# A change to a kernel

A Trainium2 kernel in Tile for eight cores. Each change is traced through the code before it is run; then its result is given, and at the end why.

## The inputs

From the reference program:

~~~python
kernel_name = 'mk_decoder_postln_d1_seqx_r8_51a411'
~~~

The reference program's inputs, by name, type and shape, before any split over the cores:

~~~text
x: bfloat16 [4, 256, 256]
ctx_512: bfloat16 [4, 256, 64]
L0_attn_Wq: bfloat16 [256, 256]
L0_attn_Wk: bfloat16 [256, 64]
L0_attn_Wv: bfloat16 [256, 64]
L0_attn_Wo: bfloat16 [256, 256]
L0_xattn_W0: bfloat16 [8, 64, 32]
L0_xattn_a_self0: bfloat16 [8, 32]
L0_xattn_a_neigh0: bfloat16 [8, 32]
L0_xattn_b0: bfloat16 [8, 32]
L0_xattn_W1: bfloat16 [8, 256, 32]
L0_xattn_a_self1: bfloat16 [8, 32]
L0_xattn_a_neigh1: bfloat16 [8, 32]
L0_xattn_b1: bfloat16 [8, 32]
L0_ffn_gate_w: bfloat16 [256, 8]
L0_ffn_gate_b: bfloat16 [8]
L0_ffn_w1: bfloat16 [8, 256, 1024]
L0_ffn_b1: bfloat16 [8, 1024]
L0_ffn_w2: bfloat16 [8, 1024, 256]
L0_ffn_b2: bfloat16 [8, 256]
~~~

## The kernel

This version passes the check below. Parts that the changes do not touch are left out, as marked.

~~~python
import numpy as np
import concourse.bass as bass
from concourse import mybir
from concourse.kernels.custom_comms.operand import DstId, remote_transfer
from concourse.libnrt import PhysicalAddress, get_dma_mask_from_physical, logical_to_physical_core_id
BF = mybir.dt.bfloat16
F32 = mybir.dt.float32
F32R = mybir.dt.float32r
U32 = mybir.dt.uint32
I32 = mybir.dt.int32
ACT = mybir.ActivationFunctionType
ALU = mybir.AluOpType
AX = mybir.AxisListType
ENG = mybir.EngineType
G8 = [list(range(8))]
ISQ = float(1.0 / np.sqrt(np.float32(8.0)))
def input_shard_spec():
    return {
        "x": (("core_a", "core_b"), None, None),
        "ctx_512": (("core_a", "core_b"), None, None),
    }
def _tables():
# ... lines 23 to 36 left out
    causal, bias = [], []
# ... lines 38 to 45 left out
def _route(arm, rank, sender=None):
    def phys_of(r):
        return logical_to_physical_core_id(arm.logical - arm.logical % 8 + r, arm.node_id_4, trn_type="TRN2")
    phys = phys_of(rank)
    mask = get_dma_mask_from_physical(arm.pa.phys if sender is None else phys_of(sender), phys)
    pa = PhysicalAddress.from_phys(phys)
    return DstId(rid=pa.rid, pnc=pa.pnc), [e for e in range(16) if mask >> e & 1]
def _mask(engines):
    return sum(1 << e for e in engines)
def kernel(tc, ins, outs):
# ... lines 56 to 62 left out
    sel_t = nc.inline_tensor(sel_np, name="tab_sel")
    with (
        tc.tile_pool(name="sb", bufs=1) as sb,
        tc.tile_pool(name="wk", bufs=3) as wk,
        tc.tile_pool(name="ps_sc", bufs=4, space=bass.MemoryType.PSUM) as ps_sc,
        tc.tile_pool(name="ps_mm", bufs=2, space=bass.MemoryType.PSUM) as ps_mm,
        tc.tile_pool(name="ps_pv", bufs=2, space=bass.MemoryType.PSUM) as ps_pv,
        tc.manual_schedule(),
    ):
        def sct(name):
            return ps_sc.tile([128, 512], F32, name=name, tag="sc")
        def mmt(name):
            return ps_mm.tile([128, 512], F32, name=name, tag="mm")
        def pvt(name):
            return ps_pv.tile([128, 512], F32, name=name, tag="pv")
        wz = sb.tile([128, 512], BF, name="wz")
        nc.vector.memset(wz[:], 0.0)
        identf = sb.tile([128, 128], F32, name="identf")
        nc.gpsimd.memset(identf[:], 0.0)
        nc.gpsimd.affine_select(out=identf[:], in_=identf[:], compare_op=ALU.not_equal, fill=1.0, base=0, pattern=[[-1, 128]], channel_multiplier=1)
        ident = sb.tile([128, 128], BF, name="ident")
        nc.gpsimd.tensor_copy(ident[:], identf[:])
        def busy(dst, n):
            for _ in range(n):
                nc.tensor.matmul(dst[:], lhsT=wz[:, 0:128], rhs=wz[:], start=True, stop=True)
        busy(pvt("warm"), 7)
        x_sb = sb.tile([128, 2, 256], BF, name="x_sb")
        nc.sync.dma_start(out=x_sb[:], in_=ins["x"][0].rearrange("(t p) d -> p t d", p=128))
        wkk = sb.tile([128, 2, 64], BF, name="wkk")
        nc.scalar.dma_start(out=wkk[:], in_=ins["L0_attn_Wk"].rearrange("(k p) n -> p k n", p=128))
        wq = sb.tile([128, 2, 256], BF, name="wq")
        nc.scalar.dma_start(out=wq[:], in_=ins["L0_attn_Wq"].rearrange("(k p) n -> p k n", p=128))
        rope = sb.tile([128, 2, 256], F32, name="rope")
        nc.sync.dma_start(out=rope[:], in_=rope_t[:, :].rearrange("p (s n) -> p s n", s=2))
        misc = sb.tile([128, misc_np.shape[1]], F32, name="misc")
# ... lines 98 to 103 left out
        wv = sb.tile([128, 2, 64], BF, name="wv")
# ... lines 105 to 110 left out
        cmask = sb.tile([128, 64], F32, name="cmask")
        nc.sync.dma_start(out=cmask[:], in_=causal_t[bass.ds(sp_par, 1), :, :].rearrange("a p f -> (a p) f"))
        ctx = sb.tile([128, 2, 64], BF, name="ctx")
        ctx_src = ins["ctx_512"][0].rearrange("(i two) d -> i two d", two=2)
        nc.sync.dma_start(out=ctx[:, 0, :], in_=ctx_src[:, bass.ds(sp_par, 1), :])
        nc.sync.dma_start(out=ctx[:, 1, :], in_=ctx_src[:, bass.ds(sp_opar, 1), :])
        w0 = sb.tile([64, 8, 32], BF, name="w0")
        nc.sync.dma_start(out=w0[:], in_=ins["L0_xattn_W0"].rearrange("h f o -> f h o"))
        def bload(key, rows, n, eng=nc.sync):
            t = sb.tile([rows, n], BF, name="bc_" + key)
            ap = ins[key][:]
            if len(ins[key].shape) == 2:
                ap = ap.rearrange("h o -> (h o)")
            eng.dma_start(out=t[:], in_=ap.rearrange("(a n) -> a n", a=1).broadcast_to([rows, n]))
            return t
        as0 = bload("L0_xattn_a_self0", 64, 256)
        an0 = bload("L0_xattn_a_neigh0", 64, 256)
        b0r = bload("L0_xattn_b0", 1, 256, nc.gpsimd)
        selr = sb.tile([8, 8, 128], F32R, name="selr")
        nc.gpsimd.dma_start(out=selr[:].bitcast(F32), in_=sel_t[:, :].rearrange("k (h n) -> k h n", h=8))
        fw1 = sb.tile([128, 8, 2, 1024], BF, name="fw1")
        fw2 = sb.tile([128, 8, 8, 256], BF, name="fw2")
        def wload(e):
            nc.sync.dma_start(out=fw1[:, e], in_=ins["L0_ffn_w1"][e].rearrange("(k p) f -> p k f", p=128))
            nc.sync.dma_start(out=fw2[:, e], in_=ins["L0_ffn_w2"][e].rearrange("(b p) d -> p b d", p=128))
        wload(0)
        wo = sb.tile([64, 4, 256], BF, name="wo")
# ... lines 138 to 140 left out
        xq = sb.tile([128, 256], BF, name="xq")
        nc.sync.dma_start(out=xq[:], in_=ins["x"][0].rearrange("(i two) d -> i two d", two=2)[:, bass.ds(sp_par, 1), :])
        w1g = sb.tile([128, 2, 8, 32], BF, name="w1g")
        for k in range(2):
            nc.sync.dma_start(out=w1g[:, k], in_=ins["L0_xattn_W1"][:, 128 * k:128 * k + 128, :].rearrange("h f o -> f h o"))
        cbias = sb.tile([128, 256], F32, name="cbias")
        nc.sync.dma_start(out=cbias[:], in_=bias_t[bass.ds(sp_par, 1), :, :].rearrange("a p f -> (a p) f"))
        as1 = bload("L0_xattn_a_self1", 128, 256)
        an1 = bload("L0_xattn_a_neigh1", 128, 256)
        b1r = bload("L0_xattn_b1", 1, 256)
        for e in range(1, 5):
            wload(e)
        gb = bload("L0_ffn_gate_b", 128, 8)
        gw = sb.tile([128, 2, 8], BF, name="gw")
        nc.sync.dma_start(out=gw[:], in_=ins["L0_ffn_gate_w"].rearrange("(k p) e -> p k e", p=128))
        fb1 = sb.tile([64, 128], BF, name="fb1")
        nc.sync.dma_start(out=fb1[:], in_=ins["L0_ffn_b1"].rearrange("e (b p) -> (e b) p", p=128))
        fb2 = sb.tile([8, 256], BF, name="fb2")
        nc.sync.dma_start(out=fb2[:], in_=ins["L0_ffn_b2"][:, :])
        nc.scalar.preload_act_table_set("natural_log_exp_and_others")
        vpad = sb.tile([128, 2, 8 * 144], F32R, name="vpad", tag="vpad")
        nc.gpsimd.memset(vpad[:].bitcast(F32), 0.0)
        vdiag = vpad[:].rearrange("p b (g c) -> p b g c", c=144)
        nc.gpsimd.memset(vdiag[:, :, :, 64:72].bitcast(F32), 1.0)
        eps_t = sb.tile([128, 1], F32, name="eps_t")
        nc.gpsimd.memset(eps_t[:], 1e-5)
        ones_r = sb.tile([1, 128], BF, name="ones_r")
        nc.gpsimd.memset(ones_r[:], 1.0)
        ones_c = sb.tile([128, 1], F32, name="ones_c")
        nc.gpsimd.memset(ones_c[:], 1.0)
        identp = sb.tile([128, 128], F32R, name="identp")
        nc.gpsimd.tensor_scalar(identp[:], identf[:], 0.8, None, op0=ALU.mult)
        identn = sb.tile([128, 128], F32R, name="identn")
        nc.gpsimd.tensor_scalar(identn[:], identf[:], -0.8, None, op0=ALU.mult)
        wkr = sb.tile([128, 2, 2, 256], BF, name="wkr")
        wk_src = wkk[:].rearrange("p k (g d) -> p (k g) d", g=8)[:, :, None, :].broadcast_to([128, 16, 4, 8])
        wk_src2 = wkk[:].rearrange("p k (g n two) -> p (k g) n two", g=8, two=2)
        nc.vector.tensor_copy(wkr[:, 0].rearrange("p k (g r d) -> p (k g) r d", g=8, r=4), wk_src)
        wk_dst = wkr[:, 1].rearrange("p k (g r n two) -> p (k g) r n two", g=8, r=4, two=2)
        for i in range(2):
            nc.vector.tensor_copy(wk_dst[:, :, :, :, i], wk_src2[:, :, None, :, 1 - i].broadcast_to([128, 16, 4, 4]))
        wqs = sb.tile([128, 2, 256], BF, name="wqs")
        wq_p = wq[:].rearrange("p k (n two) -> p (k n) two", two=2)
        wqs_p = wqs[:].rearrange("p k (n two) -> p (k n) two", two=2)
        for i in range(2):
            nc.scalar.copy(wqs_p[:, :, i], wq_p[:, :, 1 - i])
        xT = sb.tile([128, 2, 256], BF, name="xT")
        for k in range(2):
            tp = ps_mm.tile([128, 256], BF, name="tp", tag="mm")
            for t in range(2):
                nc.tensor.transpose(tp[:, 128 * t:128 * t + 128], x_sb[:, t, 128 * k:128 * k + 128], ident[:])
            nc.vector.tensor_copy(xT[:, k, :], tp[:])
        xTo = xT[:].rearrange("p k (i two) -> p k two i", two=2)
        rope_own = rope[:].rearrange("p s (i two) -> p s two i", two=2)
        kT = sb.tile([128, 2, 256], F32R, name="kT")
        qr = sb.tile([128, 2, 128], F32, name="qr")
        qbd = sb.tile([128, 2, 4, 128], F32R, name="qbd", tag="qbd")
        kps, qps = [], []
        def proj(b):
            kp = mmt("kp") if b == 0 else pvt("kp")
            qp = mmt("qp") if b == 0 else pvt("qp")
            kps.append(kp)
            qps.append(qp)
            for i in range(2):
                for k in range(2):
                    nc.tensor.matmul(kp[:, 256 * i:256 * i + 256], lhsT=wkr[:, i, k, 128 * b:128 * b + 128], rhs=xT[:, k, :], start=(k == 0), stop=(k == 1))
            for i, w in ((0, wq), (1, wqs)):
                for k in range(2):
                    nc.tensor.matmul(qp[:, 128 * i:128 * i + 128], lhsT=w[:, k, 128 * b:128 * b + 128], rhs=xTo[:, k, bass.ds(pe_par, 1), :], start=(k == 0), stop=(k == 1))
        def rotate(b):
            kt = wk.tile([128, 2, 256], F32, name="kt", bufs=2)
            nc.vector.tensor_tensor(kt[:].rearrange("p s n -> p (s n)"), kps[b][:], rope[:].rearrange("p s n -> p (s n)"), op=ALU.mult)
            nc.gpsimd.tensor_tensor(kT[:, b, :], kt[:, 0, :], kt[:, 1, :], op=ALU.add)
            qt = wk.tile([128, 2, 128], F32, name="qt", bufs=2)
# ... lines 215 to 231 left out
        def qk(b, t, gi):
            sc = sct("sc")
            rows = slice(32 * gi, 32 * gi + 32)
            if t == 0:
                nc.tensor.matmul(sc[:], lhsT=kT[rows, b, 0:128], rhs=qbd[rows, b].rearrange("p j q -> p (j q)"), start=True, stop=True, tile_position=(32 * gi, 0))
            else:
                nc.tensor.matmul(sc[:, 0:256].rearrange("p (j q) -> p j q", j=4), lhsT=kT[rows, b, 128:256], rhs=qbd[rows, b, :, 64:128], start=True, stop=True, tile_position=(32 * gi, 0))
            return sc
        def expo(t, sc):
            w = 128 if t == 0 else 64
            pt = wk.tile([128, 4, w], F32R, name=f"pt{t}", tag=f"pt{t}", bufs=6)
            nc.scalar.activation(pt[:], sc[:, 0:4 * w].rearrange("p (j q) -> p j q", j=4), ACT.Exp, scale=ISQ)
            return pt
        def mask(pt, eng=nc.vector):
            eng.tensor_tensor(pt[:, :, 0:64], pt[:, :, 0:64].bitcast(F32), cm4, op=ALU.mult)
        def pv_acc(b, t, gi, pt):
            g = 4 * b + gi
            lhs = vpad[:, t, 136 * g:136 * g + 128]
            lo = pvs[0][:, 0:256].rearrange("p (j q) -> p j q", j=4)
            hi = pvs[1][:, 0:256].rearrange("p (j q) -> p j q", j=4)
            if t == 0:
                nc.tensor.matmul(lo, lhsT=lhs, rhs=pt[:, :, 0:64], start=(g == 0), stop=(g == 7))
                nc.tensor.matmul(hi, lhsT=lhs, rhs=pt[:, :, 64:128], start=(g == 0), stop=False)
            else:
                nc.tensor.matmul(hi, lhsT=lhs, rhs=pt[:], start=False, stop=(g == 7))
        oT = sb.tile([64, 4, 128], F32R, name="oT")
        def normalise(half):
            src = pvs[half]
            yield
            lns = wk.tile([64, 256], F32, name="lns", tag="pt1", bufs=6)
            nc.scalar.activation(lns[:], src[64:128, 0:256], ACT.Ln)
            rs = wk.tile([64, 256], F32, name="rs", tag="pt1", bufs=6)
            nc.scalar.activation(rs[:], lns[:], ACT.Exp, scale=-1.0)
            yield
            nc.vector.tensor_tensor(oT[:, :, 64 * half:64 * half + 64], src[0:64, 0:256].rearrange("p (j q) -> p j q", j=4), rs[:].rearrange("p (j q) -> p j q", j=4), op=ALU.mult)
        ctp = ps_mm.tile([64, 2, 128], BF, name="ctp", tag="mm")
# ... lines 268 to 278 left out
        tmp0 = sb.tile([64, 2, 8, 32], F32, name="tmp0")
        for i, a in enumerate((as0, an0)):
            nc.gpsimd.tensor_tensor(tmp0[:, i], w0[:], a[:].rearrange("p (h o) -> p h o", h=8), op=ALU.mult)
        def fold(dst, src, n, part):
            w = 16
            while w:
                d = dst if w == 1 else src[:, :, 0:w]
                nc.gpsimd.tensor_tensor(d, src[:, :, 0:w], src[:, :, w:2 * w], op=ALU.add)
                w //= 2
        wsn0 = sb.tile([64, 16, 1], F32R, name="wsn0")
        fold(wsn0[:], tmp0[:].rearrange("p s h o -> p (s h) o"), 16, 64)
        wor = sb.tile([64, 4, 256], F32R, name="wor")
        for i in range(4):
            mask(pts[i])
        cT = sb.tile([64, 2, 128], BF, name="cT")
        cTr = sb.tile([64, 2, 128], F32R, name="cTr")
        kmx = sb.tile([128, 2], F32, name="kmx")
        qmx = sb.tile([128, 2], F32, name="qmx")
        okf = sb.tile([128, 2], F32, name="okf")
        oki = sb.tile([1, 1], I32, name="oki")
        def bound(stage):
# ... lines 300 to 307 left out
            else:
                okp = mmt("okp")
                nc.tensor.matmul(okp[0:1, 0:2], lhsT=ones_c[:], rhs=okf[:], start=True, stop=True)
                nc.vector.tensor_reduce(oki[:], okp[0:1, 0:2], axis=AX.X, op=ALU.min)
        norm0, norm1 = normalise(0), normalise(1)
        for i in range(4, 22, 2):
# ... lines 314 to 322 left out
            if i < 16:
                for k in pair:
                    mask(pts[k], nc.gpsimd if tiles[k][1] and tiles[k][2] == 1 else nc.vector)
            if i == 4:
                nc.vector.tensor_copy(cT[:], ctp[:])
                nc.gpsimd.tensor_copy(cTr[:], cT[:])
            if i == 6:
                bound(0)
# ... lines 331 to 336 left out
        next(norm0, None)
        stp = mmt("stp")
        nc.tensor.matmul(stp[0:8, 0:256], lhsT=wsn0[:, 8:16, 0], rhs=cTr[:].rearrange("p r n -> p (r n)"), start=True, stop=True)
        nc.tensor.matmul(stp[:, 256:264], lhsT=cTr[:, 0, :], rhs=wsn0[:, 0:8, 0], start=True, stop=True)
        s0 = sb.tile([128, 2, 8], F32, name="s0")
        t0 = sb.tile([8, 256], F32R, name="t0")
        nc.vector.tensor_copy(t0[:], stp[0:8, 0:256])
        nc.vector.tensor_copy(s0[:, 0], stp[:, 256:264])
        nc.vector.tensor_scalar(s0[:, 1], stp[:, 256:264], -1.0, None, op0=ALU.mult)
        nc.gpsimd.tensor_copy(wor[:], wo[:])
        def spread(banks, r, t, order=(0, 1, 2, 3)):
            w = 256 if r is None else 128
            for h in [2 * b + i for b in order for i in range(2)]:
                c = 256 * (h % 2) + 128 * (r or 0)
                nc.tensor.matmul(banks[h // 2][:, c:c + w], lhsT=selr[:, h, :], rhs=t, start=(h % 2 == 0 and not r), stop=False, skip_group_check=True)
        def bend(h, banks, sv, A, act, c0=0, c1=256):
            src = banks[h // 2][:, 256 * (h % 2) + c0:256 * (h % 2) + c1]
            if act:
                nc.scalar.activation(A[:, h, c0:c1], src, ACT.Relu, bias=sv[:, 1, h:h + 1], scale=-1.0)
            else:
                nc.vector.tensor_scalar(A[:, h, c0:c1], src, sv[:, 0, h:h + 1], 0.0, op0=ALU.add, op1=ALU.min)
        def addback(h, banks, A, act):
            dst = banks[h // 2][:, 256 * (h % 2):256 * (h % 2) + 256]
            nc.tensor.matmul(dst, lhsT=(identp if act else identn)[:], rhs=A[:, h, :], start=False, stop=True, skip_group_check=True)
        next(norm1, None)
        okv = nc.values_load(oki[0:1, 0:1], engines=[ENG.PE, ENG.Activation, ENG.DVE], min_val=0, max_val=128)
        banks0 = [sct("tb") for _ in range(4)]
        spread(banks0, None, t0[:], (0, 1))
        A0 = sb.tile([128, 8, 256], F32R, name="A0", tag="A")
        bend(2, banks0, s0, A0, False)
        for h in range(2):
            bend(h, banks0, s0, A0, True)
        w1r = sb.tile([128, 2, 272], F32R, name="w1r")
        nc.gpsimd.tensor_copy(w1r[:, :, 0:256], w1g[:].rearrange("p k h o -> p k (h o)"))
        wide = tc.alloc_semaphore("wide")
        with tc.If(okv < 128):
            fs = [wk.tile([128, 2, 256], F32, name="fs", tag="pt0", bufs=6) for _ in range(2)]
            ft = fs[0][:].rearrange("p a n -> p (a n)").rearrange("p (j q) -> p j q", j=4)
            sel32 = [wk.tile([32, 4, 128], F32R, name="sel32", tag="pt0", bufs=6) for _ in range(2)]
            mx = sb.tile([128, 32], F32, name="mx")
            mbd = wk.tile([32, 4, 128], F32R, name="mbd", tag="pt0", bufs=6)
            fe = wk.tile([128, 4, 128], F32R, name="fe", tag="pt0", bufs=6)
            fl = wk.tile([64, 256], F32, name="fl", tag="pt1", bufs=6)
            fp0, fp1 = mmt("fp0"), mmt("fp1")
            finished = {}
            with tc.tile_critical(name="wide", done=finished):
                count = [0]
                def step(eng, ops):
                    if count[0]:
                        eng.wait_ge(wide, count[0])
                    for what, a, kw in ops:
                        last = getattr(eng, what)(*a, **kw)
                    last.then_inc(wide, 1)
                    count[0] += 1
                def op(what, *a, **kw):
                    return (what, a, kw)
                V, S, T = nc.vector, nc.scalar, nc.tensor
                step(V, [op("tensor_copy", sel32[c][:], grp8[:, 4 * c:4 * c + 4, None].broadcast_to([32, 4, 128])) for c in range(2)])
                for g in range(8):
# ... lines 396 to 400 left out
                    for c, fp in enumerate((fp0, fp1)):
                        step(V, [op("tensor_tensor", fs[c][:], fp[:].rearrange("p (j n) -> p j n", j=2), cbias[:, None, :].broadcast_to([128, 2, 256]), op=ALU.add)])
                    step(V, [op("tensor_reduce", mx[:, 4 * g + 2 * c:4 * g + 2 * c + 2], fs[c][:], axis=AX.X, op=ALU.max) for c in range(2)])
                step(T, [op("transpose", fp0[0:32, 0:128], mx[:], identf[:])])
                step(V, [op("scalar_tensor_tensor", mbd[:], fp0[0:32, None, 0:128].broadcast_to([32, 4, 128]), -1.0, rep4[:, :, None].broadcast_to([32, 4, 128]), op0=ALU.mult, op1=ALU.mult)])
                for t in range(2):
                    q0, w = 64 * t, 128 - 64 * t
                    for g in range(8):
                        b, rows = g // 4, slice(32 * (g % 4), 32 * (g % 4) + 32)
                        sc = fp1[:, 0:4 * w].rearrange("p (j q) -> p j q", j=4)
                        step(T, [op("matmul", sc, lhsT=sel32[g // 4][:, g % 4, :], rhs=mbd[:, :, q0:128], start=True, stop=False)])
                        step(T, [op("matmul", sc, lhsT=kT[rows, b, 128 * t:128 * t + 128], rhs=qbd[rows, b, :, q0:128], start=False, stop=True, tile_position=(32 * (g % 4), 0))])
                        step(V, [op("tensor_scalar", ft[:, :, 0:w], sc, 0.0, None, op0=ALU.min)])
                        step(S, [op("activation", fe[:, :, 0:w], ft[:, :, 0:w], ACT.Exp, scale=ISQ)])
                        step(V, [op("tensor_tensor", fe[:, :, 0:64], fe[:, :, 0:64].bitcast(F32), cm4, op=ALU.mult)])
                        lhs = vpad[:, t, 136 * g:136 * g + 128]
                        hi = pvs[1][:, 0:256].rearrange("p (j q) -> p j q", j=4)
                        if t == 0:
                            step(T, [
                                op("matmul", pvs[0][:, 0:256].rearrange("p (j q) -> p j q", j=4), lhsT=lhs, rhs=fe[:, :, 0:64], start=(g == 0), stop=(g == 7)),
                                op("matmul", hi, lhsT=lhs, rhs=fe[:, :, 64:128], start=(g == 0), stop=False),
                            ])
                        else:
                            step(T, [op("matmul", hi, lhsT=lhs, rhs=fe[:, :, 0:64], start=False, stop=(g == 7))])
                for half in range(2):
                    step(S, [op("activation", fl[:], pvs[half][64:128, 0:256], ACT.Ln)])
                    step(S, [op("activation", fl[:], fl[:], ACT.Exp, scale=-1.0)])
                    step(V, [op("tensor_tensor", oT[:, :, 64 * half:64 * half + 64], pvs[half][0:64, 0:256].rearrange("p (j q) -> p j q", j=4), fl[:].rearrange("p (j q) -> p j q", j=4), op=ALU.mult)])
                finished[(wide, count[0])] = [*fs, *sel32, mx, mbd, fe, fl, fp0, fp1, pvs[0], pvs[1], oT]
        yp = mmt("yp")
        for j in range(4):
            nc.tensor.matmul(yp[:, 0:256], lhsT=oT[:, j, :], rhs=wor[:, j, :], start=(j == 0), stop=(j == 3))
        feat0 = sb.tile([128, 2, 8, 66], BF, name="feat0")
        nc.gpsimd.memset(feat0[:, :, :, 32:33], 1.0)
        for r in range(2):
            fp = mmt("fp")
            nc.tensor.matmul(fp[:, 0:256], lhsT=cT[:, r, :], rhs=w0[:].rearrange("p h o -> p (h o)"), start=True, stop=False)
            nc.tensor.matmul(fp[:, 0:256], lhsT=ones_r[:], rhs=b0r[:], start=False, stop=True)
            fs0 = wk.tile([128, 8, 32], F32, name="fs0", tag="pt1", bufs=6)
            nc.scalar.copy(fs0[:], fp[:, 0:256].rearrange("p (h o) -> p h o", h=8))
            nc.gpsimd.tensor_copy(feat0[:, r, :, 0:32], fs0[:])
            nc.gpsimd.tensor_tensor(feat0[:, r, :, 33:65], fs0[:], feat0[:, r, :, 0:32], op=ALU.subtract)
        tmp1 = sb.tile([128, 2, 2, 256], F32, name="tmp1")
        for i, a in enumerate((as1, an1)):
            for k in range(2):
                nc.gpsimd.tensor_tensor(tmp1[:, k, i, :], w1g[:, k].rearrange("p h o -> p (h o)"), a[:], op=ALU.mult)
        for k in range(2):
            fold(w1r[:, k, 256:272].rearrange("p (n a) -> p n a", a=1), tmp1[:, k].rearrange("p s (h o) -> p (s h) o", h=8), 16, 128)
        def ln_stats(src, nm, st=None):
            if st is None:
                st = sb.tile([128, 6], F32, name="st" + nm)
                nc.vector.bn_stats(st[:], src)
            mv = sb.tile([128, 2], F32, name="mv" + nm)
            nc.vector.bn_aggr(mv[:], st[:])
            lv = sb.tile([128, 1], F32, name="lv" + nm)
            nc.scalar.activation(lv[:], mv[:, 1:2], ACT.Ln, bias=eps_t[:])
            rstd = sb.tile([128, 1], F32, name="rstd" + nm)
            nc.scalar.activation(rstd[:], lv[:], ACT.Exp, scale=-0.5)
            return mv, rstd
        def layernorm(dst, src, nm, st=None):
            mv, rstd = ln_stats(src, nm, st)
            nc.vector.tensor_scalar(dst, src, mv[:, 0:1], rstd[:], op0=ALU.subtract, op1=ALU.mult)
        spread(banks0, None, t0[:], (2, 3))
        x1p = sb.tile([128, 256], F32, name="x1p")
        nc.vector.tensor_tensor(x1p[:], yp[:, 0:256], xq[:], op=ALU.add)
        x1 = sb.tile([128, 256], F32, name="x1")
        mv1, rstd1 = ln_stats(x1p[:], "1")
        bend(3, banks0, s0, A0, False)
        for h in range(4, 8):
            bend(h, banks0, s0, A0, True)
        for h in range(8):
            addback(h, banks0, A0, h not in (2, 3))
        nc.vector.tensor_scalar(x1[:], x1p[:], mv1[:, 0:1], rstd1[:], op0=ALU.subtract, op1=ALU.mult)
        mk = sb.tile([128, 2, 128], F32, name="mk")
        x1v = x1[:].rearrange("p (i two) -> p two i", two=2)
        for i, par in enumerate((dve_par, dve_opar)):
            nc.vector.tensor_scalar(mk[:, i:i + 1, :], x1v[:, bass.ds(par, 1), :], 1.0, 1e10, op0=ALU.subtract, op1=ALU.mult)
        mkf = mk[:].rearrange("p r i -> p (r i)")
        def gat(l, banks, feats, sv, A, finish):
            nm = sb.tile([128, 8], F32, name=f"nm{l}")
            P = sb.tile([128, 8, 256], BF, name=f"P{l}", tag="P")
            e = sb.tile([128, 9, 256], F32, name=f"e{l}", tag="vpad")
            pos = [mmt("po") for _ in range(2)]
            ptps, PTs = {}, {}
            def spin(n):
                for _ in range(n):
                    nc.tensor.matmul(pos[1][:, 256:512], lhsT=wz[:, 0:128], rhs=wz[:, 0:256], start=False, stop=False, skip_group_check=True)
            def te(h):
                nc.vector.tensor_tensor_reduce(out=e[:, h, :], in0=banks[h // 2][:, 256 * (h % 2):256 * (h % 2) + 256], in1=mkf, scale=-1.0, scalar=3.0e38, op0=ALU.add, op1=ALU.min, accum_out=nm[:, h:h + 1])
                nc.scalar.activation(P[:, h, :], e[:, h, :], ACT.Exp, bias=nm[:, h:h + 1], scale=-1.0)
            def pt_pe(hp):
                ptps[hp] = ps_pv.tile([128, 2, 2, 128], BF, name="ptp", tag="pv")
                for hh in range(2):
                    for r in range(2):
                        nc.tensor.transpose(ptps[hp][:, hh, r, :], P[:, 2 * hp + hh, 128 * r:128 * r + 128], ident[:])
            def pt_evac(hp):
                PTs[hp] = wk.tile([128, 2, 2, 128], BF, name="PT", tag="PT")
                nc.vector.tensor_copy(PTs[hp][:], ptps[hp][:])
            def pv(hp):
                pov = pos[hp // 2][:, 0:132].rearrange("p (h c) -> p h c", h=4)
                for hh in range(2):
                    h4, h = 2 * (hp % 2) + hh, 2 * hp + hh
                    for r in range(2):
                        nc.tensor.matmul(pov[:, h4, :], lhsT=PTs[hp][:, hh, r, :], rhs=feats[r][:, h, 0:33], start=(h4 == 0 and r == 0), stop=False, skip_group_check=True)
                        nc.tensor.matmul(pov[:, h4, 0:32], lhsT=PTs[hp][:, hh, r, :], rhs=feats[r][:, h, 33:65], start=False, stop=(r == 1), skip_group_check=True)
            zs = {}
            def norm(half):
                pov = pos[half][:, 0:132].rearrange("p (h c) -> p h c", h=4)
                rc = sb.tile([128, 4, 1], F32, name=f"rc{l}{half}")
                nc.vector.reciprocal(rc[:], pov[:, :, 32:33])
                z = sb.tile([128, 128], F32, name=f"z{l}{half}")
                nc.vector.tensor_tensor(z[:].rearrange("p (h o) -> p h o", h=4), pov[:, :, 0:32], rc[:].broadcast_to([128, 4, 32]), op=ALU.mult)
                ex = sb.tile([128, 128], F32, name=f"ex{l}{half}")
                nc.scalar.activation(ex[:], z[:], ACT.Exp)
                m = sb.tile([128, 128], F32, name=f"m{l}{half}")
                if l == 0:
                    nc.vector.tensor_scalar(m[:], z[:], 0.0, None, op0=ALU.max)
                else:
                    nc.vector.scalar_tensor_tensor(m[:], z[:], 0.0, x1[:, 128 * half:128 * half + 128], op0=ALU.max, op1=ALU.add)
                zs[half] = (ex, m)
            def elu(half, dst):
                ex, m = zs[half]
                nc.vector.scalar_tensor_tensor(dst, ex[:], 1.0, m[:], op0=ALU.min, op1=ALU.add)
            if l == 0:
                for h in range(4):
                    te(h)
            else:
                for b in range(4):
                    spread(banks, 1, t1n[:], (b,))
                    for h in (2 * b, 2 * b + 1):
                        bend(h, banks, sv, A, h % 2, 128, 256)
# ... lines 532 to 538 left out
            pt_pe(0)
            spin(3)
            te(5)
            pt_evac(0)
            te(6)
            pt_pe(1)
            pv(0)
            spin(3)
            te(7)
            pt_evac(1)
            pt_pe(2)
            pv(1)
            pt_evac(2)
            norm(0)
            pt_pe(3)
            pv(2)
            pt_evac(3)
            pv(3)
            finish(elu, norm)
        hT = sb.tile([128, 2, 128], F32R, name="hT")
        def fin0(elu, norm):
            hs, hTps = [], []
            for half in range(2):
                hs.append(sb.tile([128, 128], F32, name=f"h{half}"))
                hTps.append(pvt("hTp"))
            def turn(half):
                elu(half, hs[half][:])
                nc.tensor.transpose(hTps[half][:, 0:128], hs[half][:], identf[:])
            turn(0)
            norm(1)
            nc.vector.tensor_scalar(hT[:, 0, :], hTps[0][:, 0:128], -1.0, None, op0=ALU.add)
            turn(1)
            nc.vector.tensor_scalar(hT[:, 1, :], hTps[1][:, 0:128], -1.0, None, op0=ALU.add)
        gat(0, banks0, [feat0[:, 0], feat0[:, 1]], s0, A0, fin0)
        t1p = mmt("t1p")
        f1p = mmt("f1p")
        nc.tensor.matmul(f1p[:, 0:256], lhsT=ones_r[:], rhs=b1r[:], start=True, stop=False, skip_group_check=True)
        for k in range(2):
            nc.tensor.matmul(t1p[0:8, 0:128], lhsT=w1r[:, k, 264:272], rhs=hT[:, k, :], start=(k == 0), stop=(k == 1))
            nc.tensor.matmul(f1p[:, 0:272], lhsT=hT[:, k, :], rhs=w1r[:, k, :], start=False, stop=(k == 1), skip_group_check=True)
        t1o = sb.tile([8, 128], F32R, name="t1o")
        nc.vector.tensor_copy(t1o[:], t1p[0:8, 0:128])
        s1 = sb.tile([128, 2, 8], F32, name="s1")
        f1o = sb.tile([128, 8, 66], BF, name="f1o")
        nc.gpsimd.memset(f1o[:, :, 32:33], 1.0)
        nc.gpsimd.memset(f1o[:, :, 65:66], 0.0)
        f1v = f1p[:, 0:256].rearrange("p (h o) -> p h o", h=8)
        nc.scalar.copy(f1o[:, :, 0:32], f1v)
        nc.vector.tensor_copy(s1[:, 0], f1p[:, 256:264])
        nc.vector.tensor_scalar(s1[:, 1], f1p[:, 256:264], -1.0, None, op0=ALU.mult)
        nc.vector.tensor_tensor(f1o[:, :, 33:65], f1v, f1o[:, :, 0:32], op=ALU.subtract)
        banks1 = [sct("tb") for _ in range(4)]
        spread(banks1, 0, t1o[:])
        f1n = sb.tile([128, 8, 66], BF, name="f1n")
        t1n = sb.tile([8, 128], F32R, name="t1n")
        with tc.collective(replica_groups=G8, shared_outs=[t1n[:], f1n[:]], sems=3) as cc:
            passed = cc.remote_sem_update_broadcast(cc.sems[2]).ins
            for arm in tc.SwitchCoreId([ENG.Pool], n=512):
                dst, eng = _route(arm, (arm.logical % 8) ^ 1)
                cc.remote_dma_fused([remote_transfer(dst_ids=[dst], dma_engine_mask=_mask(eng[:8]), remote_sem=cc.sems[0].sem, src=t1o[:], dst=t1n[:])])
                cc.remote_dma_fused([remote_transfer(dst_ids=[dst], dma_engine_mask=_mask(eng), remote_sem=cc.sems[1].sem, src=f1o[:], dst=f1n[:])])
            cc.wait_inc(cc.sems[0], 8, acquire=[t1n[:]])
            cc.wait_inc(cc.sems[1], 16, acquire=[f1n[:]])
            cc.wait_inc(cc.sems[2], passed.remote_sem_inc(), block_collective=True)
        nc.gpsimd.tensor_copy(fw1[0:1, 5, 0, 0:1], f1n[0:1, 0, 0:1])
        for e in range(5, 8):
            wload(e)
        A1 = sb.tile([128, 8, 256], F32R, name="A1", tag="A")
        x2p = sb.tile([128, 256], F32, name="x2p")
        st2 = sb.tile([128, 2, 6], F32, name="st2")
        def fin1(elu, norm):
            for half in range(2):
                if half:
                    norm(1)
                part = x2p[:, 128 * half:128 * half + 128]
                elu(half, part)
                nc.vector.bn_stats(st2[:, half, :], part)
        for h in range(8):
            bend(h, banks1, s1, A1, h % 2, 0, 128)
        busy(pvt("busy"), 5)
        gat(1, banks1, [f1o[:], f1n[:]], s1, A1, fin1)
        x2 = sb.tile([128, 256], F32, name="x2")
        layernorm(x2[:], x2p[:], "2", st2)
        warm2 = sct("warm2")
        busy(warm2, 8)
        nc.scalar.preload_act_table_set("gelu_apprx_tanh_and_others")
        gwf = sb.tile([128, 2, 8], F32, name="gwf")
        nc.gpsimd.tensor_copy(gwf[:], gw[:])
        b2r = sb.tile([8, 256], F32R, name="b2r")
        nc.gpsimd.tensor_copy(b2r[:], fb2[:])
        b1p = ps_mm.tile([128, 64], BF, name="b1p", tag="mm")
        nc.tensor.transpose(b1p[:], fb1[:], ident[0:64, 0:64])
        b1T = sb.tile([128, 64], F32, name="b1T")
        x2Tp = mmt("x2Tp")
        for k in range(2):
            nc.tensor.transpose(x2Tp[:, 128 * k:128 * k + 128], x2[:, 128 * k:128 * k + 128], identf[:])
        x2Tb = sb.tile([128, 2, 128], BF, name="x2Tb")
        nc.vector.tensor_copy(x2Tb[:].rearrange("p k n -> p (k n)"), x2Tp[:, 0:256])
        nc.vector.tensor_copy(b1T[:], b1p[:])
        x2T = sb.tile([128, 2, 128], F32, name="x2T")
        nc.vector.tensor_copy(x2T[:].rearrange("p k n -> p (k n)"), x2Tp[:, 0:256])
        hids = []
        def gemm1(e):
            hid = wk.tile([128, 8, 128], BF, name="hid", tag="pt0", bufs=6)
            for q in range(2):
                hp = sct("hp")
                for f in range(4):
                    fb = 4 * q + f
                    for k in range(2):
                        nc.tensor.matmul(hp[:, 128 * f:128 * f + 128], lhsT=fw1[:, e, k, 128 * fb:128 * fb + 128], rhs=x2Tb[:, k, :], start=(k == 0), stop=(k == 1))
                for f in range(4):
                    fb = 4 * q + f
                    nc.scalar.activation(hid[:, fb, :], hp[:, 128 * f:128 * f + 128], ACT.Gelu_apprx_tanh, bias=b1T[:, 8 * e + fb:8 * e + fb + 1])
            hids.append(hid)
# ... lines 653 to 656 left out
        lg = sb.tile([128, 8], F32, name="lg")
        nc.vector.tensor_tensor(lg[:], lgp[:, 0:8], gb[:], op=ALU.add)
        mx8 = sb.tile([128, 8], F32, name="mx8")
        nc.vector.max(mx8[:], lg[:])
        ix8 = sb.tile([128, 8], U32, name="ix8")
        nc.vector.max_index(ix8[:], mx8[:], lg[:])
        ixf = sb.tile([128, 2], F32, name="ixf")
        nc.vector.tensor_copy(ixf[:], ix8[:, 0:2])
        dl = sb.tile([128, 1], F32, name="dl")
        nc.vector.tensor_tensor(dl[:], mx8[:, 0:1], mx8[:, 1:2], op=ALU.subtract)
        th = sb.tile([128, 1], F32, name="th")
        nc.scalar.activation(th[:], dl[:], ACT.Tanh, scale=0.5)
        wt = sb.tile([128, 2], F32, name="wt")
        nc.vector.tensor_scalar(wt[:, 0:1], th[:], 0.5, 0.5, op0=ALU.mult, op1=ALU.add)
        nc.vector.tensor_scalar(wt[:, 1:2], th[:], -0.5, 0.5, op0=ALU.mult, op1=ALU.add)
        oh = sb.tile([128, 2, 8], F32, name="oh")
        for k in range(2):
            nc.vector.tensor_scalar(oh[:, k, :], iota8, ixf[:, k:k + 1], wt[:, k:k + 1], op0=ALU.is_equal, op1=ALU.mult)
        comb = sb.tile([128, 8], F32, name="comb")
        nc.vector.tensor_tensor(comb[:], oh[:, 0, :], oh[:, 1, :], op=ALU.add)
        gemm1(1)
        acc = sb.tile([128, 256], F32, name="acc")
        cbT = sb.tile([8, 128], F32R, name="cbT")
# ... lines 680 to 696 left out
        ob = sb.tile([128, 256], BF, name="ob")
        layernorm(ob[:], acc[:], "3")
        oall = sb.tile([128, 8, 256], BF, name="oall", tag="qbd")
        nc.gpsimd.memset(oall[:], 0.0)
        with tc.collective(replica_groups=G8, shared_outs=[oall[:]], sems=1) as cc:
            for arm in tc.SwitchCoreId([ENG.Pool], n=512):
# ... lines 703 to 705 left out
                if rank == 0:
                    cc.wait_inc(cc.sems[0], sum(len(_route(arm, 0, r)[1]) for r in range(8)), acquire=[oall[:]])
        nc.sync.dma_start(
            out=out.rearrange("b (i two) d -> i b (two d)", two=2),
# ... lines 710 to 712 left out
~~~

## The check

Each version is built for the chip and then run in the instruction-level simulator with its race detector on. The run must end, and the outputs must be finite and agree with the reference within bounds. A version can fail by a data race, a semaphore race, a deadlock, NaN or inf, wrong values, a read of memory that it has not written, or a refusal by the build. The simulator fills memory that was never written with NaN and refuses most reads of bytes that still belong to an earlier tile. Tile gives a tile its slot at its first write; tiles of one tag take their slots in the order in which the code first writes them, while other ready work may be reordered; a deadlock over slots is found when the kernel is built.

## Change 1, to the kernel above

~~~diff
--- before.py
+++ after.py
@@ -126,8 +126,14 @@
         as0 = bload("L0_xattn_a_self0", 64, 256)
         an0 = bload("L0_xattn_a_neigh0", 64, 256)
         b0r = bload("L0_xattn_b0", 1, 256, nc.gpsimd)
-        selr = sb.tile([8, 8, 128], F32R, name="selr")
-        nc.gpsimd.dma_start(out=selr[:].bitcast(F32), in_=sel_t[:, :].rearrange("k (h n) -> k h n", h=8))
+        selr = sb.tile([128, 8, 128], F32R, name="selr")
+        nc.vector.memset(selr[:].bitcast(F32), 0.0)
+        t0 = sb.tile([128, 256], F32R, name="t0")
+        t1o = sb.tile([128, 128], F32R, name="t1o")
+        t1n = sb.tile([128, 128], F32R, name="t1n")
+        for t in (t0, t1o, t1n):
+            nc.vector.memset(t[:].bitcast(F32), 0.0)
+        nc.gpsimd.dma_start(out=selr[0:8].bitcast(F32), in_=sel_t[:, :].rearrange("k (h n) -> k h n", h=8))
         fw1 = sb.tile([128, 8, 2, 1024], BF, name="fw1")
         fw2 = sb.tile([128, 8, 8, 256], BF, name="fw2")
         def wload(e):
@@ -164,6 +170,8 @@
         nc.gpsimd.memset(vdiag[:, :, :, 64:72].bitcast(F32), 1.0)
         eps_t = sb.tile([128, 1], F32, name="eps_t")
         nc.gpsimd.memset(eps_t[:], 1e-5)
+        lnbig = sb.tile([128, 1], F32, name="lnbig")
+        nc.gpsimd.memset(lnbig[:], float(np.log(1e10)))
         ones_r = sb.tile([1, 128], BF, name="ones_r")
         nc.gpsimd.memset(ones_r[:], 1.0)
         ones_c = sb.tile([128, 1], F32, name="ones_c")
@@ -339,8 +347,7 @@
         nc.tensor.matmul(stp[0:8, 0:256], lhsT=wsn0[:, 8:16, 0], rhs=cTr[:].rearrange("p r n -> p (r n)"), start=True, stop=True)
         nc.tensor.matmul(stp[:, 256:264], lhsT=cTr[:, 0, :], rhs=wsn0[:, 0:8, 0], start=True, stop=True)
         s0 = sb.tile([128, 2, 8], F32, name="s0")
-        t0 = sb.tile([8, 256], F32R, name="t0")
-        nc.vector.tensor_copy(t0[:], stp[0:8, 0:256])
+        nc.vector.tensor_copy(t0[0:8], stp[0:8, 0:256])
         nc.vector.tensor_copy(s0[:, 0], stp[:, 256:264])
         nc.vector.tensor_scalar(s0[:, 1], stp[:, 256:264], -1.0, None, op0=ALU.mult)
         nc.gpsimd.tensor_copy(wor[:], wo[:])
@@ -432,20 +439,18 @@
             nc.tensor.matmul(yp[:, 0:256], lhsT=oT[:, j, :], rhs=wor[:, j, :], start=(j == 0), stop=(j == 3))
         feat0 = sb.tile([128, 2, 8, 66], BF, name="feat0")
         nc.gpsimd.memset(feat0[:, :, :, 32:33], 1.0)
+        fps = []
         for r in range(2):
-            fp = mmt("fp")
+            fp = mmt("fp") if r else pvt("fp")
             nc.tensor.matmul(fp[:, 0:256], lhsT=cT[:, r, :], rhs=w0[:].rearrange("p h o -> p (h o)"), start=True, stop=False)
             nc.tensor.matmul(fp[:, 0:256], lhsT=ones_r[:], rhs=b0r[:], start=False, stop=True)
+            fps.append(fp)
+        def feat(r):
             fs0 = wk.tile([128, 8, 32], F32, name="fs0", tag="pt1", bufs=6)
-            nc.scalar.copy(fs0[:], fp[:, 0:256].rearrange("p (h o) -> p h o", h=8))
+            nc.scalar.copy(fs0[:], fps[r][:, 0:256].rearrange("p (h o) -> p h o", h=8))
             nc.gpsimd.tensor_copy(feat0[:, r, :, 0:32], fs0[:])
             nc.gpsimd.tensor_tensor(feat0[:, r, :, 33:65], fs0[:], feat0[:, r, :, 0:32], op=ALU.subtract)
-        tmp1 = sb.tile([128, 2, 2, 256], F32, name="tmp1")
-        for i, a in enumerate((as1, an1)):
-            for k in range(2):
-                nc.gpsimd.tensor_tensor(tmp1[:, k, i, :], w1g[:, k].rearrange("p h o -> p (h o)"), a[:], op=ALU.mult)
-        for k in range(2):
-            fold(w1r[:, k, 256:272].rearrange("p (n a) -> p n a", a=1), tmp1[:, k].rearrange("p s (h o) -> p (s h) o", h=8), 16, 128)
+        feat(0)
         def ln_stats(src, nm, st=None):
             if st is None:
                 st = sb.tile([128, 6], F32, name="st" + nm)
@@ -464,17 +469,34 @@
         x1p = sb.tile([128, 256], F32, name="x1p")
         nc.vector.tensor_tensor(x1p[:], yp[:, 0:256], xq[:], op=ALU.add)
         x1 = sb.tile([128, 256], F32, name="x1")
-        mv1, rstd1 = ln_stats(x1p[:], "1")
+        st1 = sb.tile([128, 6], F32, name="st1")
+        nc.vector.bn_stats(st1[:], x1p[:])
+        mv1 = sb.tile([128, 2], F32, name="mv1")
+        nc.vector.bn_aggr(mv1[:], st1[:])
+        lv1, std1, big1, rstd1 = [sb.tile([128, 1], F32, name=n) for n in ("lv1", "std1", "big1", "rstd1")]
+        nc.scalar.activation(lv1[:], mv1[:, 1:2], ACT.Ln, bias=eps_t[:])
+        nc.scalar.activation(std1[:], lv1[:], ACT.Exp, scale=0.5)
+        nc.scalar.activation(big1[:], lv1[:], ACT.Exp, scale=-0.5, bias=lnbig[:])
+        feat(1)
+        nc.scalar.activation(rstd1[:], lv1[:], ACT.Exp, scale=-0.5)
         bend(3, banks0, s0, A0, False)
+        tmp1 = sb.tile([128, 2, 2, 256], F32, name="tmp1")
+        for i, a in enumerate((as1, an1)):
+            for k in range(2):
+                nc.gpsimd.tensor_tensor(tmp1[:, k, i, :], w1g[:, k].rearrange("p h o -> p (h o)"), a[:], op=ALU.mult)
+        for k in range(2):
+            fold(w1r[:, k, 256:272].rearrange("p (n a) -> p n a", a=1), tmp1[:, k].rearrange("p s (h o) -> p (s h) o", h=8), 16, 128)
         for h in range(4, 8):
             bend(h, banks0, s0, A0, True)
         for h in range(8):
             addback(h, banks0, A0, h not in (2, 3))
-        nc.vector.tensor_scalar(x1[:], x1p[:], mv1[:, 0:1], rstd1[:], op0=ALU.subtract, op1=ALU.mult)
+        mst = sb.tile([128, 1], F32, name="mst")
+        nc.vector.tensor_tensor(mst[:], mv1[:, 0:1], std1[:], op=ALU.add)
         mk = sb.tile([128, 2, 128], F32, name="mk")
-        x1v = x1[:].rearrange("p (i two) -> p two i", two=2)
+        x1v = x1p[:].rearrange("p (i two) -> p two i", two=2)
         for i, par in enumerate((dve_par, dve_opar)):
-            nc.vector.tensor_scalar(mk[:, i:i + 1, :], x1v[:, bass.ds(par, 1), :], 1.0, 1e10, op0=ALU.subtract, op1=ALU.mult)
+            nc.vector.tensor_scalar(mk[:, i:i + 1, :], x1v[:, bass.ds(par, 1), :], mst[:], big1[:], op0=ALU.subtract, op1=ALU.mult)
+        x1m = (x1[:], x1p[:], mv1[:, 0:1], rstd1[:])
         mkf = mk[:].rearrange("p r i -> p (r i)")
         def gat(l, banks, feats, sv, A, finish):
             nm = sb.tile([128, 8], F32, name=f"nm{l}")
@@ -503,24 +525,25 @@
                     for r in range(2):
                         nc.tensor.matmul(pov[:, h4, :], lhsT=PTs[hp][:, hh, r, :], rhs=feats[r][:, h, 0:33], start=(h4 == 0 and r == 0), stop=False, skip_group_check=True)
                         nc.tensor.matmul(pov[:, h4, 0:32], lhsT=PTs[hp][:, hh, r, :], rhs=feats[r][:, h, 33:65], start=False, stop=(r == 1), skip_group_check=True)
-            zs = {}
-            def norm(half):
+            rcs, zs, exs, ms = {}, {}, {}, {}
+            def norm_a(half):
                 pov = pos[half][:, 0:132].rearrange("p (h c) -> p h c", h=4)
-                rc = sb.tile([128, 4, 1], F32, name=f"rc{l}{half}")
-                nc.vector.reciprocal(rc[:], pov[:, :, 32:33])
-                z = sb.tile([128, 128], F32, name=f"z{l}{half}")
-                nc.vector.tensor_tensor(z[:].rearrange("p (h o) -> p h o", h=4), pov[:, :, 0:32], rc[:].broadcast_to([128, 4, 32]), op=ALU.mult)
-                ex = sb.tile([128, 128], F32, name=f"ex{l}{half}")
-                nc.scalar.activation(ex[:], z[:], ACT.Exp)
-                m = sb.tile([128, 128], F32, name=f"m{l}{half}")
+                rcs[half] = sb.tile([128, 4, 1], F32, name=f"rc{l}{half}")
+                nc.vector.reciprocal(rcs[half][:], pov[:, :, 32:33])
+            def norm_b(half):
+                pov = pos[half][:, 0:132].rearrange("p (h c) -> p h c", h=4)
+                zs[half] = sb.tile([128, 128], F32, name=f"z{l}{half}")
+                nc.vector.tensor_tensor(zs[half][:].rearrange("p (h o) -> p h o", h=4), pov[:, :, 0:32], rcs[half][:].broadcast_to([128, 4, 32]), op=ALU.mult)
+                exs[half] = sb.tile([128, 128], F32, name=f"ex{l}{half}")
+                nc.scalar.activation(exs[half][:], zs[half][:], ACT.Exp)
+            def norm_c(half):
+                ms[half] = sb.tile([128, 128], F32, name=f"m{l}{half}")
                 if l == 0:
-                    nc.vector.tensor_scalar(m[:], z[:], 0.0, None, op0=ALU.max)
+                    nc.vector.tensor_scalar(ms[half][:], zs[half][:], 0.0, None, op0=ALU.max)
                 else:
-                    nc.vector.scalar_tensor_tensor(m[:], z[:], 0.0, x1[:, 128 * half:128 * half + 128], op0=ALU.max, op1=ALU.add)
-                zs[half] = (ex, m)
+                    nc.vector.scalar_tensor_tensor(ms[half][:], zs[half][:], 0.0, x1[:, 128 * half:128 * half + 128], op0=ALU.max, op1=ALU.add)
             def elu(half, dst):
-                ex, m = zs[half]
-                nc.vector.scalar_tensor_tensor(dst, ex[:], 1.0, m[:], op0=ALU.min, op1=ALU.add)
+                nc.vector.scalar_tensor_tensor(dst, exs[half][:], 1.0, ms[half][:], op0=ALU.min, op1=ALU.add)
             if l == 0:
                 for h in range(4):
                     te(h)
@@ -548,15 +571,21 @@
             pt_evac(1)
             pt_pe(2)
             pv(1)
+            spin(3)
             pt_evac(2)
-            norm(0)
             pt_pe(3)
             pv(2)
+            spin(2)
             pt_evac(3)
+            norm_a(0)
+            norm_b(0)
             pv(3)
-            finish(elu, norm)
+            norm_a(1)
+            norm_c(0)
+            norm_b(1)
+            return finish(elu, norm_c)
         hT = sb.tile([128, 2, 128], F32R, name="hT")
-        def fin0(elu, norm):
+        def fin0(elu, norm_c):
             hs, hTps = [], []
             for half in range(2):
                 hs.append(sb.tile([128, 128], F32, name=f"h{half}"))
@@ -564,40 +593,40 @@
             def turn(half):
                 elu(half, hs[half][:])
                 nc.tensor.transpose(hTps[half][:, 0:128], hs[half][:], identf[:])
+            def proj1(k):
+                nc.tensor.matmul(t1p[0:8, 0:128], lhsT=w1r[:, k, 264:272], rhs=hT[:, k, :], start=(k == 0), stop=(k == 1))
+                nc.tensor.matmul(f1p[:, 0:272], lhsT=hT[:, k, :], rhs=w1r[:, k, :], start=False, stop=(k == 1), skip_group_check=True)
             turn(0)
-            norm(1)
+            t1p, f1p = mmt("t1p"), mmt("f1p")
+            nc.tensor.matmul(f1p[:, 0:256], lhsT=ones_r[:], rhs=b1r[:], start=True, stop=False, skip_group_check=True)
+            norm_c(1)
             nc.vector.tensor_scalar(hT[:, 0, :], hTps[0][:, 0:128], -1.0, None, op0=ALU.add)
             turn(1)
+            proj1(0)
             nc.vector.tensor_scalar(hT[:, 1, :], hTps[1][:, 0:128], -1.0, None, op0=ALU.add)
-        gat(0, banks0, [feat0[:, 0], feat0[:, 1]], s0, A0, fin0)
-        t1p = mmt("t1p")
-        f1p = mmt("f1p")
-        nc.tensor.matmul(f1p[:, 0:256], lhsT=ones_r[:], rhs=b1r[:], start=True, stop=False, skip_group_check=True)
-        for k in range(2):
-            nc.tensor.matmul(t1p[0:8, 0:128], lhsT=w1r[:, k, 264:272], rhs=hT[:, k, :], start=(k == 0), stop=(k == 1))
-            nc.tensor.matmul(f1p[:, 0:272], lhsT=hT[:, k, :], rhs=w1r[:, k, :], start=False, stop=(k == 1), skip_group_check=True)
-        t1o = sb.tile([8, 128], F32R, name="t1o")
-        nc.vector.tensor_copy(t1o[:], t1p[0:8, 0:128])
+            proj1(1)
+            nc.vector.tensor_copy(t1o[0:8], t1p[0:8, 0:128])
+            return f1p
+        f1p = gat(0, banks0, [feat0[:, 0], feat0[:, 1]], s0, A0, fin0)
         s1 = sb.tile([128, 2, 8], F32, name="s1")
+        nc.vector.tensor_copy(s1[:, 0], f1p[:, 256:264])
+        nc.vector.tensor_scalar(s1[:, 1], f1p[:, 256:264], -1.0, None, op0=ALU.mult)
         f1o = sb.tile([128, 8, 66], BF, name="f1o")
         nc.gpsimd.memset(f1o[:, :, 32:33], 1.0)
         nc.gpsimd.memset(f1o[:, :, 65:66], 0.0)
         f1v = f1p[:, 0:256].rearrange("p (h o) -> p h o", h=8)
         nc.scalar.copy(f1o[:, :, 0:32], f1v)
-        nc.vector.tensor_copy(s1[:, 0], f1p[:, 256:264])
-        nc.vector.tensor_scalar(s1[:, 1], f1p[:, 256:264], -1.0, None, op0=ALU.mult)
         nc.vector.tensor_tensor(f1o[:, :, 33:65], f1v, f1o[:, :, 0:32], op=ALU.subtract)
         banks1 = [sct("tb") for _ in range(4)]
         spread(banks1, 0, t1o[:])
         f1n = sb.tile([128, 8, 66], BF, name="f1n")
-        t1n = sb.tile([8, 128], F32R, name="t1n")
-        with tc.collective(replica_groups=G8, shared_outs=[t1n[:], f1n[:]], sems=3) as cc:
+        with tc.collective(replica_groups=G8, shared_outs=[t1n[0:8], f1n[:]], sems=3) as cc:
             passed = cc.remote_sem_update_broadcast(cc.sems[2]).ins
             for arm in tc.SwitchCoreId([ENG.Pool], n=512):
                 dst, eng = _route(arm, (arm.logical % 8) ^ 1)
-                cc.remote_dma_fused([remote_transfer(dst_ids=[dst], dma_engine_mask=_mask(eng[:8]), remote_sem=cc.sems[0].sem, src=t1o[:], dst=t1n[:])])
+                cc.remote_dma_fused([remote_transfer(dst_ids=[dst], dma_engine_mask=_mask(eng[:8]), remote_sem=cc.sems[0].sem, src=t1o[0:8], dst=t1n[0:8])])
                 cc.remote_dma_fused([remote_transfer(dst_ids=[dst], dma_engine_mask=_mask(eng), remote_sem=cc.sems[1].sem, src=f1o[:], dst=f1n[:])])
-            cc.wait_inc(cc.sems[0], 8, acquire=[t1n[:]])
+            cc.wait_inc(cc.sems[0], 8, acquire=[t1n[0:8]])
             cc.wait_inc(cc.sems[1], 16, acquire=[f1n[:]])
             cc.wait_inc(cc.sems[2], passed.remote_sem_inc(), block_collective=True)
         nc.gpsimd.tensor_copy(fw1[0:1, 5, 0, 0:1], f1n[0:1, 0, 0:1])
@@ -606,16 +635,16 @@
         A1 = sb.tile([128, 8, 256], F32R, name="A1", tag="A")
         x2p = sb.tile([128, 256], F32, name="x2p")
         st2 = sb.tile([128, 2, 6], F32, name="st2")
-        def fin1(elu, norm):
+        def fin1(elu, norm_c):
             for half in range(2):
                 if half:
-                    norm(1)
+                    norm_c(1)
                 part = x2p[:, 128 * half:128 * half + 128]
                 elu(half, part)
                 nc.vector.bn_stats(st2[:, half, :], part)
         for h in range(8):
             bend(h, banks1, s1, A1, h % 2, 0, 128)
-        busy(pvt("busy"), 5)
+        nc.vector.tensor_scalar(x1m[0], x1m[1], x1m[2], x1m[3], op0=ALU.subtract, op1=ALU.mult)
         gat(1, banks1, [f1o[:], f1n[:]], s1, A1, fin1)
         x2 = sb.tile([128, 256], F32, name="x2")
         layernorm(x2[:], x2p[:], "2", st2)
~~~

### Trace

1. The hunks in order.
 - `selr` grows to 128 rows, is zeroed on VectorE, then rows 0:8 are loaded. `t0`, `t1o` and `t1n` become 128-row tiles, created early and zeroed.
 - `lnbig` is new, [128, 1].
 - `t0[0:8]` receives the copy from `stp`.
 - The `fp` tiles go one to tag pv and one to tag mm; their evacuation becomes `feat(r)`. `tmp1` and its folds move later.
 - Layernorm 1 is opened up (`st1`, `mv1`, `lv1`, `std1`, `big1`, `rstd1`, `mst`), and `mk` comes from `x1p`.
 - `norm` is split into `norm_a`, `norm_b` and `norm_c`; two `spin` calls are added.
 - `fin0` now holds `t1p`, `f1p` and their matmuls, and returns `f1p`.
 - The exchange uses `t1o[0:8]` and `t1n[0:8]`.
 - `fin1` takes `norm_c`; `busy(pvt("busy"), 5)` goes, and `x1` is written there instead.

2. Padded contraction. `spread` uses `lhsT=selr[:, h, :]`, now [128, 128], and `t0[:]`, [128, 256]. Could rows 8 to 127 hold NaN? Row 0 to 7: memset, then the DMA into `selr[0:8]` or `tensor_copy(t0[0:8], ...)`. Row 64 and row 127: memset only, zero in both operands, so each adds 0*0. All four memsets name the whole tile. Both operands start at partition 0 and K is 128. The memset-then-DMA overlap on `selr` is a write-after-write that Tile's access history orders. `.bitcast(F32)` for a zero memset of an F32R tile has the same form as `vpad`.

3. Padded bytes. `selr` stays at 8*128*4 = 4096 bytes per partition, since a short tile already reserves its bytes on every partition. `t0`, `t1o` and `t1n` likewise do not grow. The new tiles are `lnbig`, `std1`, `big1` and `mst`, four bytes of data each; growth is negligible.

4. The exchange into `t1n`. Can a peer's write to `t1n[0:8]` land before the local memset and be erased? The memset is an access to `t1n` traced far earlier. The collective declares `shared_outs=[t1n[0:8], f1n[:]]`, and those bytes are what its opening must take over from earlier local accessors. The final collective rests on the same relation more tightly: `memset(oall[:], 0.0)` stands directly before `shared_outs=[oall[:]]`, and a late memset there would wipe results. Here thousands of instructions separate the two. After arrival, `wait_inc(cc.sems[0], 8, acquire=[t1n[0:8]])` covers every byte the peer writes; the read of `t1n[:]` by `spread(banks, 1, t1n[:], (b,))` overlaps the acquired rows and the memset rows. Source and destination remain 8 rows of 512 bytes, and the mask `eng[:8]` still gives 8 increments. The semaphore counts agree.

5. `fp` slots. Tag pv has two slots, held by `pvs[0]` and `pvs[1]`. Does `fps[0]` collide with them? Their last readers are `normalise` and the `tc.If` block, both traced earlier and both feeding `oT`, which `yp` reads before `fps[0]` is written on the same TensorE queue. Tag mm: `yp` takes one slot, `fps[1]` the other; `stp` and `okp` have been read before. Then `pos[1]` (first written by `spin`) and `pos[0]` need `yp` (read by the `x1p` add) and `fps[1]` (read by `feat(1)`), both issued before `gat(0)`. No cycle: `feat(1)` sits on ScalarE behind Ln(`lv1`), which waits for VectorE, `x1p` and `yp`, none of which waits for `pos`.

6. `feat0` is complete before use. `feat(0)` and `feat(1)` write columns 0:32 and 33:65 for r = 0 and 1, the memset column 32. `pv` reads 0:33 and 33:65. Column 65 is never read. Closed.

7. `tmp1` moved. It writes `w1r[:, k, 256:272]`; the first reader is `proj1` in `gat(0)`, traced after. `w1g`, `as1` and `an1` are loaded long before.

8. The mask. Before: ((x1p-mean)*rstd - 1)*1e10. After: (x1p - (mean+std))*(1e10*rstd), algebraically equal. `std1` = exp(0.5*lv), `big1` = exp(-0.5*lv + ln 1e10), finite, about 1e10/std. Could the coarse Exp flip a softmax choice? An error in `std1` shifts a whole row alike, and one in `big1` scales a whole row alike, so the order within a row survives; the shift drops out of the softmax. Rounding of the subtraction is of the size `x1` already had. `bias=lnbig[:]` is a [128, 1] pointer, and `mst` and `big1` share F32, which the Trainium skill requires of two pointer scalars in one VectorE instruction.

9. Late `x1`. Who reads it before its write? `norm_c` only under l == 1, within `gat(1)`; the write stands just before that call. `x1p`, `mv1` and `rstd1` are bufs=1 tiles under their own names; `ln_stats` is no longer called with "1", so the names do not repeat. The printed code has no other reader.

10. `norm` split, run by hand. pv(2); spin(2); evac 3; norm_a(0), norm_b(0) read `pos[0]`, complete after pv(1); pv(3); norm_a(1); norm_c(0); norm_b(1). `elu(0)` needs `exs[0]` and `ms[0]`, both made. `elu(1)` follows `norm_c(1)` in `fin0`, and in `fin1` under `if half`. No key is missing.

11. Added `spin` calls. They add zeros to `pos[1][:, 256:512]`. After pv(1), `pos[1]` is unopened; pv(2) then clears the bank's written bits with start=True. Could the second, spin(2), spoil pv(2)'s sums? It touches columns 256 to 511 only, start=False; pv uses 0 to 131. The skill states that a matmul sets bits by column, so the sums survive, and nobody reads the spun columns.

12. `fin0` slots. `turn(0)` writes `hTps[0]` in tag pv, needing `ptp` 2 or 3 evacuated: done earlier. `f1p` is first written next, needing a `pos` slot: the last reads are norm_b(0) and norm_b(1), both ahead of `elu(0)` on VectorE. `t1p` follows in proj1(0). proj1(0) reads `hT[:, 0]`, proj1(1) reads `hT[:, 1]` after its write. `f1p` columns 256:272: the bias matmul's start clears the bank, k=0 overwrites, k=1 adds. `proj1` finds `t1p` and `f1p` assigned before it is called. In `gat(1)` `pos` waits for readers of both, all traced before.

13. Removed `busy` carried no data; its pv slot only passes to `ptp`. `_tables`, `bound`, parts of `gat` and `rotate` are unseen and not needed for these points.

14. Weighing. No fault stands. The riskiest new access is the local memset of `t1n` against the peer's write, closed by `shared_outs=[t1n[0:8], f1n[:]]`; next comes the mask, closed because its errors are uniform in a row. The forecast is a pass.

Verdict before the run: it passes the check (chance of passing: 85 in 100).

### Result

The version read memory that it had not written, or went out of bounds.

~~~text
concourse.bass_interp.WorkerFailure: Worker process crashed during simulation: 1 (exit code 1), 2 (exit code 1), 5 (exit code 1), 6 (exit code 1), 7 (exit code 1), 8 (exit code 1)
Worker 1 raised RuntimeError: Attempt to read data for psum tensor po_2084 (id: 56) accessed memory that's potentially conflicting with
- po_886 (line 75, id: 42)
(The other workers' errors are in this exception's `raised`, and on stderr.)
~~~

## Trying a fix

`po_2084` is `pos[1]` of `gat(1)`; `po_886` is an earlier `po`, by slot order `pos[1]` of `gat(0)`. The added `spin(2)` runs after the `start=True` of `pv(2)`, so it sets the written-bits of columns 256:512 in all four quadrants; `pv(3)` clears none. `t1p` takes that bank, but its output `[0:8]` clears quadrant 0 only. Freed first by the `t1o` copy, the bank goes to the next `pos[1]`, whose first `spin`, `start=False`, adds onto bytes of `po_886` in partitions 32 to 127: the refused read. A repair must open the bank at that first write. Every spin before `pv(2)` has nothing to preserve, so `start=True` belongs there, whatever tile came before; `spin(2)` keeps `start=False`. Dropping `spin(2)` would lose its filler.

~~~diff
--- before.py
+++ after.py
@@ -505,7 +505,7 @@
             pos = [mmt("po") for _ in range(2)]
             ptps, PTs = {}, {}
-            def spin(n):
+            def spin(n, start=True):
                 for _ in range(n):
-                    nc.tensor.matmul(pos[1][:, 256:512], lhsT=wz[:, 0:128], rhs=wz[:, 0:256], start=False, stop=False, skip_group_check=True)
+                    nc.tensor.matmul(pos[1][:, 256:512], lhsT=wz[:, 0:128], rhs=wz[:, 0:256], start=start, stop=False, skip_group_check=True)
             def te(h):
                 nc.vector.tensor_tensor_reduce(out=e[:, h, :], in0=banks[h // 2][:, 256 * (h % 2):256 * (h % 2) + 256], in1=mkf, scale=-1.0, scalar=3.0e38, op0=ALU.add, op1=ALU.min, accum_out=nm[:, h:h + 1])
@@ -576,5 +576,5 @@
             pt_pe(3)
             pv(2)
-            spin(2)
+            spin(2, False)
             pt_evac(3)
             norm_a(0)
~~~

Each early spin now clears its whole bank on all 128 partitions and overwrites, so no inherited bit can make it read an older tile. `pv(2)` still opens columns 0:132 afterwards. `spin(2, False)` then overwrites cleared columns and leaves the sums of `pv(2)` alone. No tile, slot or count changes. The risks left are a call of `spin` in left-out lines, likely before `pv(2)`, and a later fault that the crash hid, such as a value error. Chance of passing: 86 in 100.

The patched version passed the check.

The pass confirms that opening the bank at the early spins removes the refused read, and it shows no second fault; the patched version was not run on a chip. The slot order behind `t1p` is traced from the code, and no run tested it alone. The patch removes the refused read: stale bytes are no longer accumulated. By the reading below, a chip's outputs would be the same without it (not run). Of the two matmuls of `spin(2, False)`, only the first overwrites; the second adds zeros to those zeros. It adds no wait and keeps `spin(2)` and the rest of the change. The try's "A repair must open the bank at that first write" was too strict: dropping `spin(2)`, or moving it before `pv(2)`, would also leave those columns clear for the next tile (not run).

## Why change 1 failed

The deciding rule is the PSUM page's of the Trainium skill: a matmul without a start adds where the written bit is set, and a start clears only the quadrants it writes. Before the change, the start of `pv(2)` followed every printed spin and left those columns clear. On a chip only zeros are added to columns nobody reads, and `pv(2)` restarts columns 0 to 131, so only the checker objects (not run).

The trace in hindsight. Step 11 went wrong. It asked whether `spin(2)` could spoil `pv(2)`'s sums and closed on "nobody reads the spun columns". It assumed that a `start=False` matmul is no read, and it stopped at the end of one `gat` call. It even noted that `pv(2)` clears the bits, without asking what state `spin(2)` leaves for the slot's next owners.

The printed order showed it: in the passing kernel both printed `spin(3)` calls precede `pv(2)`.

Step 12 followed the mm slots for waits, and the written bits of `f1p` alone. Carrying the bits along, through `t1p`'s 8-row start, would have met the failure. Step 14's "No fault stands" inherited this, and its ranking of risks left the spins out. Step 4's "thousands of instructions" was never counted.

To carry over. When a matmul that leaves written bits set is moved or added, follow those bits into the slot's next tiles, quadrant by quadrant, until starts have cleared them in every quadrant or a matmul without a start reaches them.
